# A change to a kernel

A Trainium2 kernel in raw Bass for eight cores. Each change is traced through the code before it is run; then its result is given, and at the end why.

## The inputs

From the reference program:

~~~python
kernel_name = 'mk_seq_preln_d1_jaxref_1024_5deb16'
def setup_inputs(seed: int = 0):
    np.random.seed(seed)
    _w = jnp.asarray
    def _L0_attn_setup():
        import jax, jax.numpy as jnp
        import numpy as np
        HEAD_SIZE = 64
        key = jax.random.key(seed)
        ks = jax.random.split(key, 5)
        B, N, D, H, E, O = (2, 2048, 1024, 16, HEAD_SIZE, 1024)
        return {'query': jax.random.normal(ks[0], (B, N, D), dtype=jnp.float32), 'Wq': jax.random.normal(ks[1], (H, D, E), dtype=jnp.float32) / np.sqrt(D), 'Wk': jax.random.normal(ks[2], (H, D, E), dtype=jnp.float32) / np.sqrt(D), 'Wv': jax.random.normal(ks[3], (H, D, E), dtype=jnp.float32) / np.sqrt(D), 'Wp': jax.random.normal(ks[4], (H * E, O), dtype=jnp.float32) / np.sqrt(H * E), 'bp': jnp.zeros((O,), dtype=jnp.float32)}
    _L0_attn_in = _L0_attn_setup()
    def _L0_ffn_setup():
        import jax, jax.numpy as jnp
        import numpy as np
        THRESHOLD = 0.1
        key = jax.random.key(seed)
        k1, k2, k3 = jax.random.split(key, 3)
        B, S, D, E = (4, 4096, 1024, 8)
        inputs = jax.random.normal(k1, (B, S, D), dtype=jnp.float32)
        gate_w = jax.random.normal(k2, (D, E), dtype=jnp.float32) * 0.02
        gate_b = jnp.zeros((E,), dtype=jnp.float32)
        expert_w = jax.random.normal(k3, (E, D, D), dtype=jnp.float32) * 0.02
        expert_b = jnp.zeros((E, D), dtype=jnp.float32)
        return {'inputs': inputs, 'gate_w': gate_w, 'gate_b': gate_b, 'expert_w': expert_w, 'expert_b': expert_b}
    _L0_ffn_in = _L0_ffn_setup()
    _d = {
        "L0_attn_query": _L0_attn_in["query"],
        "L0_attn_Wq": _L0_attn_in["Wq"],
        "L0_attn_Wk": _L0_attn_in["Wk"],
        "L0_attn_Wv": _L0_attn_in["Wv"],
        "L0_attn_Wp": _L0_attn_in["Wp"],
        "L0_attn_bp": _L0_attn_in["bp"],
        "L0_ffn_gate_w": _L0_ffn_in["gate_w"],
        "L0_ffn_gate_b": _L0_ffn_in["gate_b"],
        "L0_ffn_expert_w": _L0_ffn_in["expert_w"],
        "L0_ffn_expert_b": _L0_ffn_in["expert_b"],
    }
    _x0 = _d["L0_attn_query"]
    _d["L0_attn_query"] = jax.random.normal(jax.random.fold_in(jax.random.key(seed), 1), (4, 4096, 1024), dtype=_x0.dtype)
    del _x0
    return _d
~~~

## The kernel

This version passes the check below. Parts that the changes do not touch are left out, as marked.

~~~python
import numpy as np
from contextlib import ExitStack
import concourse.bass as bass
import concourse.mybir as mybir
from concourse.bass_utils import run_bass_kernel_spmd
F32 = mybir.dt.float32
BF16 = mybir.dt.bfloat16
AF = mybir.ActivationFunctionType
ALU = mybir.AluOpType
AX = mybir.AxisListType.X
CFG_FULL = dict(D=1024, H=16, NSEQ=4096, QH=2048, NE=8)
def build_program(cfg):
    D, H, NSEQ, QH, NE = (cfg[k] for k in ("D", "H", "NSEQ", "QH", "NE"))
    DC = D // 128
    NP = H // 2
    NT = QH // 128
    TB = 512
    NTB = NSEQ // TB
    NQB = QH // TB
    NCH = NSEQ // 128
    NB = NP * NQB
    NS = NB * NCH
    NTASK = NE * 2
    NOST = 4
    NEST = 4
    nc = bass.Bass(trn_type="TRN2", target_bir_lowering=False)
    def dram_in(name, shape):
        return nc.dram_tensor(name, shape, F32, kind="ExternalInput").ap()
# ... lines 29 to 39 left out
    y = nc.dram_tensor("y", [QH, D], F32, kind="ExternalOutput").ap()
    Kd = nc.dram_tensor("Kd", [NP, 128, 2, NSEQ], BF16, kind="Internal").ap()
    Qd = nc.dram_tensor("Qd", [NP, 128, 2, QH], BF16, kind="Internal").ap()
    Vd = nc.dram_tensor("Vd", [NP, 128, NCH, 256], BF16, kind="Internal").ap()
    es = ExitStack()
    with es:
        def sb(name, shape, dt=F32):
            return es.enter_context(nc.sbuf_tensor(name, shape, dt))
# ... lines 48 to 51 left out
        rec = sb("rec", [128, 8])
# ... lines 53 to 64 left out
        K1 = 1024
        def at(name, off, shape, dt=F32):
            return nc.alloc_sbuf_tensor_at(name, shape, dt, offset=base + off)
        VW = 130
        kb = [at("kb%d" % i, 65 * K1 // 2 * i, [128, 2 * NSEQ], BF16) for i in range(2)]
        vb = [at("vb%d" % i, 65 * K1 // 2 * i + 16 * K1, [128, NCH * 2 * VW], BF16) for i in range(2)]
        qb_ = [at("qb%d" % i, 65 * K1 + 2 * K1 * i, [128, 2 * TB], BF16) for i in range(3)]
        pb = [at("pb%d" % i, 71 * K1 + 6 * K1 * i, [128, 2048], BF16) for i in range(4)]
        pl = [at("pl%d" % i, 75 * K1 + 6 * K1 * i, [128, 1024], BF16) for i in range(4)]
        ev = at("ev", 95 * K1, [128, 8 * 129])
        onr = at("onr", 99 * K1 + 512, [128, TB])
        wpst = at("wpst", 101 * K1 + 512, [128, TB])
        oh = at("oh", 104 * K1, [128, NP * QH], BF16)
        ol = at("ol", 136 * K1, [128, NP * QH], BF16)
        wph = at("wph", 168 * K1, [128, DC * D], BF16)
        wpl = at("wpl", 184 * K1, [128, DC * D], BF16)
        wkh = at("wkh", 32 * K1 + 512, [128, DC * D], BF16)
        wkl = at("wkl", 48 * K1 + 512, [128, DC * D], BF16)
# ... lines 83 to 91 left out
        WPLACE = (184, 188, 16, 20, 24, 28)
        wst = [at("wst%d" % i, o * K1, [128, D]) for i, o in enumerate(WPLACE)]
        NW = len(WPLACE)
# ... lines 95 to 106 left out
        sT = at("sT", 194 * K1, [128, NT * 128], BF16)
        xh2 = at("xh2", 104 * K1, [128, DC * QH], BF16)
        xl2 = at("xl2", 136 * K1, [128, DC * QH], BF16)
        def psum(on, name, w):
            return on.enter_context(nc.psum_tensor(name, [128, w], F32))
        with ExitStack() as e1:
            psG = [psum(e1, "psG%d" % i, 512) for i in range(4)]
            psT = [psum(e1, "psT%d" % i, 1024) for i in range(2)]
        with ExitStack() as e1:
            psO = [psum(e1, "psO%d" % i, 512) for i in range(3)]
            psR = psum(e1, "psR", 512)
            psS = [psum(e1, "psS%d" % i, 1024) for i in range(2)]
        with ExitStack() as e1:
            psX = psum(e1, "psX", 1024)
            psM = psum(e1, "psM", 512)
            psE = psum(e1, "psE", 512)
            psP = [psum(e1, "psP%d" % i, 1024) for i in range(2)]
        def sm(name):
            return es.enter_context(nc.semaphore(name))
        tTr, tG, tS, tP, tB, tPj, tGm, tSt, tBe, tY = (
            sm(n) for n in ("tTr", "tG", "tS", "tP", "tB", "tPj", "tGm", "tSt", "tBe", "tY"))
        aRs, aHi, aW, aG, aE, aV, aO, aWp, aGe, aSc, aEw, aBp, aBe = (
            sm(n) for n in ("aRs", "aHi", "aW", "aG", "aE", "aV", "aO", "aWp", "aGe", "aSc", "aEw", "aBp", "aBe"))
        vIn, vSt, vLn, vLo, vW, vG, vP, vV, vN, vO, vWp, vOn = (
            sm(n) for n in ("vIn", "vSt", "vLn", "vLo", "vW", "vG", "vP", "vV", "vN", "vO", "vWp", "vOn"))
        vX, vZ, vS, vSh, vBp, vBk, vBe, vEw, vY = (
            sm(n) for n in ("vX", "vZ", "vS", "vSh", "vBp", "vBk", "vBe", "vEw", "vY"))
        dC, dP0, dP7, dBp, dBe, dO, dWp = (sm(n) for n in ("dC", "dP0", "dP7", "dBp", "dBe", "dO", "dWp"))
        dI = sm("dI")
        dXp = [sm("dXp%d" % i) for i in range(4)]
        dX = [sm("dX%d" % i) for i in range(2)]
        dW = [sm("dW%d" % i) for i in range(NW)]
        dS = [sm("dS%d" % i) for i in range(NOST)]
        dKV = [sm("dKV%d" % i) for i in range(2)]
        dQ = [sm("dQ%d" % i) for i in range(3)]
        dR = [sm("dR%d" % i) for i in range(2)]
        dE = [sm("dE%d" % i) for i in range(NEST)]
        block = es.enter_context(nc.Block())
        def gens(tb):
            out = [("k", p) for p in range(NP)]
            if tb < NQB:
                out += [("q", p) for p in range(NP)]
            return out + [("v", (h, t)) for h in range(2) for t in range(4)]
        def first_gen(tb):
            return 24 * min(tb, NQB) + 16 * max(tb - NQB, 0)
        NG = first_gen(NTB)
        NLN = NSEQ // 128
        def side(tb, j):
            i = j - 8 if tb == 0 else j
            return (4 * (tb + 1) + i // 4, i % 4) if tb + 1 < NTB and 0 <= i < 16 else (None, None)
        def weight_chunks(tb, j):
            if tb > 0 or j < 4 or j >= 16:
                return range(0)
            return range(2 * j, 2 * j + 2) if j < 8 else range(j + 8, j + 9)
        def x_place(L):
            if L < 4:
                return xpro[L], dXp[L], 16
            return xst[L % 2], dX[L % 2], 16 * ((L - 4) // 2 + 1)
        WSRC = [wk] * 8 + [wq] * 8 + [wv] * 8
        WHI = [wkh] * 8 + [wqh] * 8 + [wvh] * 8
        WLO = [wkl] * 8 + [wql] * 8 + [wvl] * 8
        def wcols(q):
            c = q % 8
            return slice(c * D, (c + 1) * D)
        def xt_half(buf, L, h):
            return bass.AP(buf[(L // 4) % 2], h * 4 * TB + (L % 4) * 128, [[DC * TB, 128], [TB, 4], [1, 128]])
        def x2_half(buf, t, h):
            return bass.AP(buf, h * 4 * QH + t * 128, [[DC * QH, 128], [QH, 4], [1, 128]])
        def out_parts(g, kind):
            o = ost[g % NOST]
            if kind == "v":
                return tuple(bass.AP(o, z, [[2 * TB, 128], [128, 8], [1, 64]]) for z in (64, 0))
            return o[:, 0:TB], o[:, TB:2 * TB]
        def ph(b, s, t):
            i = s * TB + t * 128
            return pb[b][:, 2 * i + 1:2 * (i + 128):2]
        def regions():
            return [(r // 2, r % 2, r // 3, r % 3 * 129) for r in range(8)]
        def values_of(b, c0, c1):
            return bass.AP(vb[b], c0 * 2 * VW, [[NCH * 2 * VW, 128], [VW, 2 * (c1 - c0)], [1, 128]])
        BW = (387, 387, 258)
        def steps_after(B):
            return (B + 1) * NCH
        def sync_prog(e):
            def x_tile(L):
                x, sem, _ = x_place(L)
                if L >= 6:
                    e.wait_ge(vLn, L - 1)
                e.dma_start(x[:, :], xin[L * 128:(L + 1) * 128, :]).then_inc(sem, 16)
            def w_chunk(q):
                c = q % 8
                if q >= NW:
                    e.wait_ge(vW, q - NW + 1)
                e.dma_start(wst[q % NW][:, :], WSRC[q][c * 128:(c + 1) * 128, :]).then_inc(dW[q % NW], 16)
            x_tile(0)
# ... lines 202 to 214 left out
            def first_pair(tb, sem):
                e.dma_start(kb[0][:, :].rearrange("p (z n) -> p z n", z=2)[:, :, tb * TB:(tb + 1) * TB],
                            Kd[0, :, :, tb * TB:(tb + 1) * TB]).then_inc(sem, 16)
                e.dma_start(values_of(0, tb * 4, tb * 4 + 4),
                            Vd[0, :, tb * 4:(tb + 1) * 4, :].rearrange("p c (h f) -> p (c h) f", h=2)).then_inc(sem, 16)
            def stored(g):
                for s in range(NOST):
                    n = (g - s) // NOST + 1
                    if n > 0:
                        e.wait_ge(dS[s], 16 * n)
            def q_block(B):
                p, qb = divmod(B, NQB)
                b = B % 3
                if B >= 3:
                    e.wait_ge(tS, (B - 2) * NCH)
                e.dma_start(qb_[b][:, :].rearrange("p (z n) -> p z n", z=2),
                            Qd[p, :, :, qb * TB:(qb + 1) * TB]).then_inc(dQ[b], 16)
            for tb in range(NTB):
                g0 = first_gen(tb)
                for j, (kind, k) in enumerate(gens(tb)):
                    g = g0 + j
                    L, phase = side(tb, j)
                    if phase == 2 and L + 1 < NLN:
                        x_tile(L + 1)
                    for q in weight_chunks(tb, j):
                        if q + NW < len(WSRC):
                            w_chunk(q + NW)
                    e.wait_ge(vG, g + 1)
                    o = ost[g % NOST]
                    if kind == "v":
# ... lines 245 to 265 left out
            for B in range(NB):
                p, qb = divmod(B, NQB)
                if qb == 0 and p + 1 < NP:
                    if p == 0:
                        e.wait_ge(tG, NG)
                    else:
                        e.wait_ge(tP, NQB * NCH * p)
                    e.dma_start(kb[(p + 1) % 2][:, :].rearrange("p (z n) -> p z n", z=2),
                                Kd[p + 1, :, :, :]).then_inc(dKV[(p + 1) % 2], 16)
                    e.dma_start(values_of((p + 1) % 2, 0, NCH),
                                Vd[p + 1, :, :, :].rearrange("p c (h f) -> p (c h) f", h=2)).then_inc(dKV[(p + 1) % 2], 16)
                if B + 2 < NB:
                    q_block(B + 2)
                if 8 <= B < 24:
                    i = B - 8
                    if i >= 1:
                        e.wait_ge(vWp, i)
                    c, h = divmod(i, 2)
                    e.dma_start(wpst[:, :], wp[c * 128:(c + 1) * 128, h * TB:(h + 1) * TB]).then_inc(dWp, 16)
            def res_tile(t):
                e.dma_start(acc[:, t * D:(t + 1) * D], xin[t * 128:(t + 1) * 128, :]).then_inc(dR[t // 8], 16)
            e.wait_ge(tP, NQB * NCH * (NP - 1))
            for t in range(8):
                res_tile(t)
            e.wait_ge(tP, NS)
            for t in range(8, NT):
                res_tile(t)
            def expert_chunk(ti, c):
                ei, h = divmod(ti, 2)
                n = ti * DC + c
                if n >= NEST:
                    e.wait_ge(vEw, n - NEST + 1)
                e.dma_start(est[n % NEST][:, :], we[ei, c * 128:(c + 1) * 128, h * TB:(h + 1) * TB]).then_inc(dE[n % NEST], 16)
# ... lines 299 to 315 left out
        def y_tile(e, ti, t):
            h = ti % 2
            e.wait_ge(vY, ti * NT + t + 1)
            e.dma_start(y[t * 128:(t + 1) * 128, h * TB:(h + 1) * TB],
                        acc[:, t * D + h * TB:t * D + (h + 1) * TB]).then_inc(dO, 16)
        def tensor_prog(e):
            def mm3(out, lh, ll, rh, rl, start, stop):
                e.matmul(out, lh, rh, start=start, stop=False)
                e.matmul(out, lh, rl, start=False, stop=False)
                return e.matmul(out, ll, rh, start=False, stop=stop)
            def transposes(L):
                e.wait_ge(vLn, L + 1)
                if L >= 2:
                    e.wait_ge(vLo, 2 * (L - 1))
                for h in range(2):
                    for j in range(4):
                        c = h * 4 + j
                        r = e.transpose(psT[L % 2][:, c * 128:(c + 1) * 128],
                                        lnx[L % 2][:, c * 128:(c + 1) * 128], ident[:, :])
                    r.then_inc(tTr, 1)
            def project(tb, j, kind, k):
# ... lines 337 to 339 left out
                if g >= 4:
                    e.wait_ge(vG, g - 3)
                if j == 0 and tb > 0:
                    e.wait_ge(vLo, 8 * (tb + 1))
                for c in range(DC):
                    if tb == 0 and j in (8, 16):
                        e.wait_ge(vW, j + c + 1)
                    if kind == "v":
                        h, t = k
# ... lines 349 to 357 left out
            def first_keys():
                e.wait_ge(vLo, 8)
                for c in range(DC):
                    e.wait_ge(vW, c + 1)
                    xs = slice(c * TB, (c + 1) * TB)
                    for p in range(4):
                        ws = slice(c * D + p * 128, c * D + (p + 1) * 128)
                        r = mm3(psG[p][:, :], wkh[:, ws], wkl[:, ws], xth[0][:, xs], xtl[0][:, xs],
                                c == 0, c == DC - 1)
                        if c == DC - 1:
                            r.then_inc(tG, 1)
# ... lines 369 to 376 left out
                    L, phase = side(tb, j)
                    if phase == 2:
                        transposes(L)
            def scores(n):
                B, c = divmod(n, NCH)
                p, qb = divmod(B, NQB)
                if n >= 2:
                    e.wait_ge(aE, n - 1)
                if c == 0:
                    e.wait_ge(dQ[B % 3], 16 * (B // 3 + 1))
                    if qb == 0:
                        if p == 0:
                            e.wait_ge(dP0, 32 * (NTB - 1))
                        else:
                            e.wait_ge(dKV[p % 2], 32 * ((p - 1) // 2 + 1) if p % 2 else 32 * (p // 2))
                if n == NCH - 4:
                    e.wait_ge(dP7, 32)
                k, q = kb[p % 2], qb_[B % 3]
                for i, (zk, zq) in enumerate(((0, 0), (0, 1), (1, 0))):
                    for s in range(2):
                        rows = slice(64 * s, 64 * s + 64)
                        r = e.matmul(psS[n % 2][:, s * 512:(s + 1) * 512],
                                     k[rows, zk * NSEQ + c * 128:zk * NSEQ + (c + 1) * 128],
                                     q[rows, zq * TB:(zq + 1) * TB], start=(i == 0), stop=(i == 2))
                r.then_inc(tS, 1)
            def values(n):
                B, c = divmod(n, NCH)
                v = vb[(B // NQB) % 2]
                b = n % 4
                e.wait_ge(vP, n + 1)
                if n == 0:
                    e.wait_ge(vG, NG)
                    e.wait_ge(vOn, 1)
                if c == 0 and B == NQB:
                    e.wait_ge(vOn, 2)
                for t, s, bank, col in regions():
                    if c == 0 and B >= 1 and col == 0:
                        if bank < 2:
                            e.wait_ge(aV, 2 * (B - 1) + bank + 1)
                        else:
                            e.wait_ge(vV, B)
                    o = (2 * c + s) * VW
                    i = s * TB + t * 128
                    e.matmul(psO[bank][:, col:col + 129], ph(b, s, t), v[:, o:o + 129],
                             start=(c == 0 and col == 0), stop=False)
                    r = e.matmul(psO[bank][:, col + 64:col + 129], pl[b][:, i:i + 128], v[:, o + 64:o + 129],
                                 start=False, stop=(c == NCH - 1 and col + 129 == BW[bank]))
                r.then_inc(tP, 1)
            def turn(B):
                e.wait_ge(vN, 2 * (B + 1))
                if B >= 1:
                    e.wait_ge(vO, 2 * B)
                for t in range(4):
                    r = e.transpose(psR[:, t * 128:(t + 1) * 128], onr[:, t * 128:(t + 1) * 128], ident[:, :])
                r.then_inc(tB, 1)
            for k in range(NS // 2):
                scores(2 * k)
                scores(2 * k + 1)
                B, r = divmod(2 * k, NCH)
                if r == 12 and B >= 1:
                    turn(B - 1)
                if k >= 1:
                    values(2 * k - 2)
                    values(2 * k - 1)
            values(NS - 2)
            values(NS - 1)
            turn(NB - 1)
            def project_out(t):
                ps = psP[t % 2]
                if t >= 2:
                    e.wait_ge(vX, t - 1)
                else:
                    e.wait_ge(aE, NS)
                if t == 0:
                    e.wait_ge(vWp, 16)
                if t % 4 == 0:
                    e.wait_ge(vO, 2 * (NB - NQB + t // 4 + 1))
                for p in range(NP):
                    os = slice(p * QH + t * 128, p * QH + (t + 1) * 128)
                    for h in range(2):
                        ws = slice(p * D + h * TB, p * D + (h + 1) * TB)
                        mm3(ps[:, h * TB:(h + 1) * TB], oh[:, os], ol[:, os], wph[:, ws], wpl[:, ws],
                            p == 0, False)
                for h in range(2):
                    r = e.matmul(ps[:, h * TB:(h + 1) * TB], onesk[:, :], bpk[:, h * TB:(h + 1) * TB],
                                 start=False, stop=True)
                r.then_inc(tPj, 1)
            def transposes2(t):
                L = NLN + t
                e.wait_ge(vLn, L + 1)
                if t >= 1:
                    e.wait_ge(vLo, 2 * L)
                else:
                    e.wait_ge(aV, 2 * NB)
                for h in range(2):
                    for j in range(4):
                        c = h * 4 + j
                        r = e.transpose(psX[:, c * 128:(c + 1) * 128], ln2[t % 2][:, c * 128:(c + 1) * 128],
                                        ident[:, :])
                    r.then_inc(tTr, 1)
            def gate(t):
                e.wait_ge(vLo, 2 * (NLN + t + 1))
                if t == 0:
                    e.wait_ge(vV, NB)
                for c in range(DC):
                    xs = slice(c * QH + t * 128, c * QH + (t + 1) * 128)
                    r = mm3(psM[:, t * NE:(t + 1) * NE], xh2[:, xs], xl2[:, xs], gwh[:, c * NE:(c + 1) * NE],
                            gwl[:, c * NE:(c + 1) * NE], c == 0, c == DC - 1)
                r.then_inc(tGm, 1)
            def gates_turned(t):
                if t == 0:
                    e.wait_ge(vSh, 1)
                    e.wait_ge(vO, 2 * NB)
                if t >= 2:
                    e.wait_ge(aSc, t - 1)
                e.matmul((psM, psE)[t % 2][:, 128:256], s128[:, t * 128:(t + 1) * 128],
                         identb[:, :], start=True, stop=True).then_inc(tSt, 1)
            def expert_bias(h, t):
                n = h * NT + t
                if n == 0:
                    e.wait_ge(aSc, NT)
                    e.wait_ge(vBk, 2)
                else:
                    e.wait_ge(vBe, n)
                e.matmul(psE[:, :], sT[:, t * 128:(t + 1) * 128], bek[:, h * TB:(h + 1) * TB],
                         start=True, stop=True).then_inc(tBe, 1)
            def expert_tile(ti, t):
# ... lines 504 to 512 left out
                if ti == 0:
                    e.wait_ge(vLo, 2 * (NLN + t + 1))
                for c in range(DC):
                    xs = slice(c * QH + t * 128, c * QH + (t + 1) * 128)
# ... lines 517 to 535 left out
        def scalar_prog(a):
            def root(L):
                a.wait_ge(vSt, L + 1)
                a.activation(stats[:, 3:4], stats[:, 2:3], AF.Sqrt).then_inc(aRs, 1)
            def upper(L):
                for h in range(2):
                    a.wait_ge(tTr, 2 * L + h + 1)
                    a.copy(xt_half(xth, L, h), psT[L % 2][:, h * 512:(h + 1) * 512]).then_inc(aHi, 1)
            def weight(q):
                a.wait_ge(dW[q % NW], 16 * (q // NW + 1))
                a.copy(WHI[q][:, wcols(q)], wst[q % NW][:, :]).then_inc(aW, 1)
            def small_upper():
                a.wait_ge(dC, 32)
                a.copy(gwh[:, :], gstg[:, :]).then_inc(aBp, 1)
                a.copy(identb[:, :], ident[:, :]).then_inc(aBp, 1)
                a.wait_ge(dBp, 32)
                for r in (0, 32):
                    a.copy(bph[r:r + 1, :], bp32[r:r + 1, :]).then_inc(aBp, 1)
            a.wait_ge(dI, 16)
            for L in range(4):
# ... lines 556 to 561 left out
            for tb in range(NTB):
                for j, (kind, k) in enumerate(gens(tb)):
# ... lines 564 to 571 left out
                    if kind == "v":
                        src = src.rearrange("t (p f) -> t p f", p=8)
                    a.copy(hi, src).then_inc(aG, 1)
                    if tb == 1 and j == 2:
                        small_upper()
# ... lines 577 to 579 left out
                    elif phase == 3:
                        if j == 3 and tb >= 1:
                            a.wait_ge(tG, first_gen(tb))
                        upper(L)
            def expo(n):
                a.wait_ge(tS, n + 1)
                if n >= 4:
                    a.wait_ge(tP, n - 3)
                a.activation(pb[n % 4].bitcast(F32)[:, :], psS[n % 2][:, :], AF.Exp,
                             bias=negs[:, 0:1], scale=0.125).then_inc(aE, 1)
            def take_out(B):
                a.wait_ge(tP, steps_after(B))
                if B >= 1:
                    a.wait_ge(vN, 2 * B)
                for i in range(2):
                    a.copy(ev[:, i * 387:(i + 1) * 387], psO[i][:, 0:387]).then_inc(aV, 1)
            def out_upper(B):
                p, qb = divmod(B, NQB)
                a.wait_ge(tB, B + 1)
                a.copy(oh[:, p * QH + qb * TB:p * QH + (qb + 1) * TB], psR[:, :]).then_inc(aO, 1)
            def proj_weight(i):
                c, h = divmod(i, 2)
                a.wait_ge(dWp, 16 * (i + 1))
                a.copy(wph[:, c * D + h * TB:c * D + (h + 1) * TB], wpst[:, :]).then_inc(aWp, 1)
            a.wait_ge(vIn, 1)
            for n in range(NS):
                B, c = divmod(n, NCH)
                expo(n)
                if B >= 1 and c == 1:
                    take_out(B - 1)
                if B >= 1 and c == 14:
                    out_upper(B - 1)
                if 8 <= B < 24 and c == 24:
                    proj_weight(B - 8)
            take_out(NB - 1)
            out_upper(NB - 1)
            def upper2(t):
                for h in range(2):
                    a.wait_ge(tTr, 2 * (NLN + t) + h + 1)
                    if h == 0:
                        a.wait_ge(tPj, t + 1)
                    a.copy(x2_half(xh2, t, h), psX[:, h * 512:(h + 1) * 512]).then_inc(aHi, 1)
            def gate_exp():
                a.wait_ge(vZ, 1)
                a.activation(gex[:, :], gkp[:, :], AF.Exp).then_inc(aGe, 1)
            def gates_out(t):
                a.wait_ge(tSt, t + 1)
                a.copy(sT[:, t * 128:(t + 1) * 128],
                       (psM, psE)[t % 2][:, 128:256]).then_inc(aSc, 1)
            def bias_upper():
                a.wait_ge(dBe, 48)
                a.wait_ge(vBk, 1)
                for r in (0, 32, 64):
                    a.copy(bek[r:r + NE, :], be32[r:r + NE, :]).then_inc(aBe, 1)
            def expert_weight(ti, c):
                n = ti * DC + c
                sl = ti % 2
                a.wait_ge(dE[n % NEST], 16 * (n // NEST + 1))
                if c == 0:
                    if ti == 0:
                        a.wait_ge(tP, NS)
                    elif ti == 1:
                        a.wait_ge(tPj, NT)
                    else:
                        a.wait_ge(tY, NT * (ti - 1))
                a.copy(weh[sl][:, c * TB:(c + 1) * TB], est[n % NEST][:, :]).then_inc(aEw, 1)
            for i in range(NT + 1):
                if i < NT:
# ... lines 648 to 663 left out
        def vector_prog(v):
            def statistics(L, x):
                for h in range(2):
                    v.bn_stats(bst[:, 6 * h:6 * h + 6], x[:, h * 512:(h + 1) * 512])
                v.drain()
                v.bn_aggr(stats[:, 0:2], bst[:, :])
                v.drain()
                v.tensor_add(stats[:, 4:5], stats[:, 1:2], eps[:, :])
                v.drain()
                v.reciprocal(stats[:, 2:3], stats[:, 4:5]).then_inc(vSt, 1)
            def normalize(L, x, out):
                v.wait_ge(aRs, L + 1)
                v.scalar_tensor_tensor(stats[:, 5:6], stats[:, 0:1], -1.0, stats[:, 3:4], ALU.mult, ALU.mult)
                v.drain()
                v.tensor_scalar(out, x, stats[:, 3:4], stats[:, 5:6], ALU.mult, ALU.add).then_inc(vLn, 1)
            def stats_x(L):
                x, sem, there = x_place(L)
                v.wait_ge(sem, there)
                v.drain()
                statistics(L, x[:, :])
            def norm_x(L):
                if L >= 2:
                    v.wait_ge(tTr, 2 * (L - 1))
                normalize(L, x_place(L)[0][:, :], lnx[L % 2][:, :])
            def lower(L):
                for h in range(2):
                    v.wait_ge(aHi, 2 * L + h + 1)
                    v.tensor_tensor(xt_half(xtl, L, h), psT[L % 2][:, h * 512:(h + 1) * 512],
                                    xt_half(xth, L, h), ALU.subtract).then_inc(vLo, 1)
            def weight(q):
                v.wait_ge(aW, q + 1)
                v.tensor_tensor(WLO[q][:, wcols(q)], wst[q % NW][:, :], WHI[q][:, wcols(q)],
                                ALU.subtract).then_inc(vW, 1)
            v.memset(eps[:, :], 1e-5)
            v.memset(negs[:, :], -16.0)
            v.memset(onesk[:, :], 1.0)
            v.memset(bpk[:, :], 0.0).then_inc(vIn, 1)
            def small_lower():
                v.wait_ge(aBp, 4)
                v.tensor_tensor(gwl[:, :], gstg[:, :], gwh[:, :], ALU.subtract)
                v.drain()
                v.tensor_copy(bpk[0:1, :], bph[0:1, :])
                v.tensor_tensor(bpk[32:33, :], bp32[32:33, :], bph[32:33, :], ALU.subtract).then_inc(vBp, 1)
                v.drain()
                v.memset(bass.AP(vb[0], 128, [[NCH * 2 * VW, 128], [VW, 2 * NCH], [1, 1]]), 1.0).then_inc(vOn, 1)
            stats_x(0)
            norm_x(0)
# ... lines 711 to 724 left out
            for tb in range(NTB):
                for j, (kind, k) in enumerate(gens(tb)):
# ... lines 727 to 733 left out
                    v.wait_ge(aG, g + 1)
                    v.tensor_tensor(lo, src, hi, ALU.subtract).then_inc(vG, 1)
                    if tb == 1 and j == 2:
                        small_lower()
                    L, phase = side(tb, j)
                    if phase == 0:
                        stats_x(L)
                    elif phase == 1:
                        norm_x(L)
                    elif phase == 3:
                        lower(L)
            def split(n):
                b = n % 4
                v.wait_ge(aE, n + 1)
                v.tensor_tensor(pl[b][:, :], pb[b].bitcast(F32)[:, :], pb[b][:, 1:2048:2],
                                ALU.subtract).then_inc(vP, 1)
            def take_out(B):
                v.wait_ge(tP, steps_after(B))
                v.tensor_copy(ev[:, 774:1032], psO[2][:, 0:258]).then_inc(vV, 1)
            def part(i, o):
                return bass.AP(ev, i * 4 * 129 + o, [[8 * 129, 128], [129, 4], [1, 64]])
            def block_half(i):
                return onr[:, i * 256:(i + 1) * 256].rearrange("p (r f) -> p r f", r=4)
            def add_parts(B, i):
                if i == 0:
                    v.wait_ge(aV, 2 * (B + 1))
                    if B >= 1:
                        v.wait_ge(tB, B)
                    v.drain()
                    v.reciprocal(rec[:, :], bass.AP(ev, 128, [[8 * 129, 128], [129, 8], [1, 1]]))
                v.tensor_tensor(block_half(i), part(i, 0), part(i, 64), ALU.add)
            def scale_out(B, i):
                v.drain()
                v.tensor_tensor(block_half(i), block_half(i),
                                bass.AP(rec, i * 4, [[8, 128], [1, 4], [0, 64]]), ALU.mult).then_inc(vN, 1)
            def out_lower(B, i):
                p, qb = divmod(B, NQB)
                o = p * QH + qb * TB + i * 256
                v.wait_ge(aO, B + 1)
                v.tensor_tensor(ol[:, o:o + 256], psR[:, i * 256:(i + 1) * 256], oh[:, o:o + 256],
                                ALU.subtract).then_inc(vO, 1)
            def proj_weight(i):
                c, h = divmod(i, 2)
                ws = slice(c * D + h * TB, c * D + (h + 1) * TB)
                v.wait_ge(aWp, i + 1)
                v.tensor_tensor(wpl[:, ws], wpst[:, :], wph[:, ws], ALU.subtract).then_inc(vWp, 1)
            v.wait_ge(tG, NG)
            v.memset(bass.AP(vb[1], 128, [[NCH * 2 * VW, 128], [VW, 2 * NCH], [1, 1]]), 1.0).then_inc(vOn, 1)
            for n in range(NS):
                B, c = divmod(n, NCH)
                split(n)
                if B >= 1:
                    if c == 1:
                        take_out(B - 1)
                    if c in (3, 5):
                        add_parts(B - 1, c // 5)
                    if c in (7, 9):
                        scale_out(B - 1, c // 9)
                    if c in (16, 18):
                        out_lower(B - 1, c // 18)
                if 8 <= B < 24 and c == 25:
                    proj_weight(B - 8)
            take_out(NB - 1)
            for i in range(2):
                add_parts(NB - 1, i)
            for i in range(2):
                scale_out(NB - 1, i)
            for i in range(2):
                out_lower(NB - 1, i)
            def add_proj(t):
                o = acc[:, t * D:(t + 1) * D]
                if t % 8 == 0:
                    v.wait_ge(dR[t // 8], 16 * 8)
                v.wait_ge(tPj, t + 1)
                v.tensor_tensor(o, o, psP[t % 2][:, :], ALU.add).then_inc(vX, 1)
            def lower2(t):
                for h in range(2):
                    v.wait_ge(aHi, 2 * (NLN + t) + h + 1)
                    v.tensor_tensor(x2_half(xl2, t, h), psX[:, h * 512:(h + 1) * 512], x2_half(xh2, t, h),
                                    ALU.subtract).then_inc(vLo, 1)
            def by_tile(x, k=0):
                return bass.AP(x, k * NT, [[4 * NT, 128], [1, NT], [0, NE]])
            def grid(x):
                return x[:, :].rearrange("p (t g) -> p t g", t=NT)
            def gate_logits():
                v.wait_ge(tGm, NT)
                v.tensor_tensor(grid(gkp), psM[:, 0:NT * NE].rearrange("p (t g) -> p t g", t=NT),
                                bass.AP(gbr, 0, [[NE, 128], [0, NT], [1, NE]]), ALU.add)
                v.drain()
                v.reduce_max(gsm[:, 0:NT], grid(gkp), axis=AX)
                v.drain()
                v.tensor_tensor(grid(gkp), grid(gkp), by_tile(gsm), ALU.subtract).then_inc(vZ, 1)
# ... lines 826 to 842 left out
            def gate_parts():
                def part(r):
                    return bass.AP(s128, r, [[NT * 128, 128], [128, NT], [1, NE]])
                v.tensor_copy(part(0), grid(s_all))
                v.tensor_copy(part(32), grid(s_all))
                v.drain()
                v.tensor_tensor(part(64), grid(s_all), part(0), ALU.subtract).then_inc(vSh, 1)
            def bias_lower():
                v.wait_ge(aBe, 3)
                v.tensor_tensor(bek[32:32 + NE, :], be32[32:32 + NE, :], bek[32:32 + NE, :],
                                ALU.subtract).then_inc(vBk, 1)
            def add_expert_bias(h, t):
                n = h * NT + t
                o = acc[:, t * D + h * TB:t * D + (h + 1) * TB]
                v.wait_ge(tBe, n + 1)
                v.drain()
                v.tensor_tensor(o, o, psE[:, :], ALU.add).then_inc(vBe, 1)
            def expert_weight(ti, c):
                n = ti * DC + c
                sl = ti % 2
                v.wait_ge(aEw, n + 1)
                v.tensor_tensor(wel[sl][:, c * TB:(c + 1) * TB], est[n % NEST][:, :],
                                weh[sl][:, c * TB:(c + 1) * TB], ALU.subtract).then_inc(vEw, 1)
            def add_expert(ti, t):
                ei, h = divmod(ti, 2)
                n = ti * NT + t
                o = acc[:, t * D + h * TB:t * D + (h + 1) * TB]
                v.wait_ge(tY, n + 1)
                v.scalar_tensor_tensor(o, psP[(n // 2) % 2][:, (n % 2) * 512:(n % 2 + 1) * 512],
                                       s_all[:, t * NE + ei:t * NE + ei + 1], o,
                                       ALU.mult, ALU.add).then_inc(vY, 1)
            for i in range(NT + 1):
                if i < NT:
# ... lines 876 to 906 left out
def _prep_inputs(cfg, L0_attn_query, Wq, Wk, Wv, Wp, bp, gate_w, gate_b,
                 expert_w, expert_b):
    D, H, NSEQ, QH, NE = (cfg["D"], cfg["H"], cfg["NSEQ"], cfg["QH"], cfg["NE"])
    NP = H // 2
    x = np.ascontiguousarray(np.asarray(L0_attn_query, dtype=np.float32))
    B = x.shape[0]
# ... lines 913 to 946 left out
def kernel(L0_attn_query, L0_attn_Wq, L0_attn_Wk, L0_attn_Wv, L0_attn_Wp,
# ... lines 948 to 955 left out
    B, NSEQ, D, QH = 4, cfg["NSEQ"], cfg["D"], cfg["QH"]
# ... lines 957 to 962 left out
~~~

## The check

Each version is built for the chip and then run in the instruction-level simulator with its race detector on. The run must end, and the outputs must be finite and agree with the reference within bounds. A version can fail by a data race, a semaphore race, a deadlock, NaN or inf, wrong values, a read of memory that it has not written, or a refusal by the build. The simulator fills memory that was never written with NaN and refuses most reads of bytes that still belong to an earlier tile.

## Change 1, to the kernel above

~~~diff
--- before.py
+++ after.py
@@ -68,12 +68,13 @@
         VW = 130
         kb = [at("kb%d" % i, 65 * K1 // 2 * i, [128, 2 * NSEQ], BF16) for i in range(2)]
         vb = [at("vb%d" % i, 65 * K1 // 2 * i + 16 * K1, [128, NCH * 2 * VW], BF16) for i in range(2)]
-        qb_ = [at("qb%d" % i, 65 * K1 + 2 * K1 * i, [128, 2 * TB], BF16) for i in range(3)]
-        pb = [at("pb%d" % i, 71 * K1 + 6 * K1 * i, [128, 2048], BF16) for i in range(4)]
-        pl = [at("pl%d" % i, 75 * K1 + 6 * K1 * i, [128, 1024], BF16) for i in range(4)]
-        ev = at("ev", 95 * K1, [128, 8 * 129])
-        onr = at("onr", 99 * K1 + 512, [128, TB])
-        wpst = at("wpst", 101 * K1 + 512, [128, TB])
+        qb_ = [at("qb%d" % i, 65 * K1 + 2 * K1 * i, [128, 2 * TB], BF16) for i in range(2)]
+        NPB = 5
+        pb = [at("pb%d" % i, 69 * K1 + 6 * K1 * i, [128, 2048], BF16) for i in range(NPB)]
+        pl = [at("pl%d" % i, 73 * K1 + 6 * K1 * i, [128, 1024], BF16) for i in range(NPB)]
+        ev = at("ev", 99 * K1, [128, 8 * 65])
+        onr = at("onr", 101 * K1 + 256, [128, TB])
+        wpst = at("wpst", 202 * K1, [128, TB])
         oh = at("oh", 104 * K1, [128, NP * QH], BF16)
         ol = at("ol", 136 * K1, [128, NP * QH], BF16)
         wph = at("wph", 168 * K1, [128, DC * D], BF16)
@@ -113,9 +114,10 @@
             psG = [psum(e1, "psG%d" % i, 512) for i in range(4)]
             psT = [psum(e1, "psT%d" % i, 1024) for i in range(2)]
         with ExitStack() as e1:
-            psO = [psum(e1, "psO%d" % i, 512) for i in range(3)]
-            psR = psum(e1, "psR", 512)
-            psS = [psum(e1, "psS%d" % i, 1024) for i in range(2)]
+            psO = [psum(e1, "psO%d" % i, 512) for i in range(2)]
+            psS2 = psum(e1, "psS2", 1024)
+            psS = [psum(e1, "psS%d" % i, 1024) for i in range(2)] + [psS2]
+            psR = psS2
         with ExitStack() as e1:
             psX = psum(e1, "psX", 1024)
             psM = psum(e1, "psM", 512)
@@ -127,8 +129,8 @@
             sm(n) for n in ("tTr", "tG", "tS", "tP", "tB", "tPj", "tGm", "tSt", "tBe", "tY"))
         aRs, aHi, aW, aG, aE, aV, aO, aWp, aGe, aSc, aEw, aBp, aBe = (
             sm(n) for n in ("aRs", "aHi", "aW", "aG", "aE", "aV", "aO", "aWp", "aGe", "aSc", "aEw", "aBp", "aBe"))
-        vIn, vSt, vLn, vLo, vW, vG, vP, vV, vN, vO, vWp, vOn = (
-            sm(n) for n in ("vIn", "vSt", "vLn", "vLo", "vW", "vG", "vP", "vV", "vN", "vO", "vWp", "vOn"))
+        vIn, vSt, vLn, vLo, vW, vG, vP, vN, vO, vWp, vOn = (
+            sm(n) for n in ("vIn", "vSt", "vLn", "vLo", "vW", "vG", "vP", "vN", "vO", "vWp", "vOn"))
         vX, vZ, vS, vSh, vBp, vBk, vBe, vEw, vY = (
             sm(n) for n in ("vX", "vZ", "vS", "vSh", "vBp", "vBk", "vBe", "vEw", "vY"))
         dC, dP0, dP7, dBp, dBe, dO, dWp = (sm(n) for n in ("dC", "dP0", "dP7", "dBp", "dBe", "dO", "dWp"))
@@ -138,7 +140,7 @@
         dW = [sm("dW%d" % i) for i in range(NW)]
         dS = [sm("dS%d" % i) for i in range(NOST)]
         dKV = [sm("dKV%d" % i) for i in range(2)]
-        dQ = [sm("dQ%d" % i) for i in range(3)]
+        dQ = [sm("dQ%d" % i) for i in range(2)]
         dR = [sm("dR%d" % i) for i in range(2)]
         dE = [sm("dE%d" % i) for i in range(NEST)]
         block = es.enter_context(nc.Block())
@@ -181,10 +183,18 @@
             i = s * TB + t * 128
             return pb[b][:, 2 * i + 1:2 * (i + 128):2]
         def regions():
-            return [(r // 2, r % 2, r // 3, r % 3 * 129) for r in range(8)]
+            return [(r // 2, r % 2, r // 4, r % 4 * 65) for r in range(8)]
         def values_of(b, c0, c1):
             return bass.AP(vb[b], c0 * 2 * VW, [[NCH * 2 * VW, 128], [VW, 2 * (c1 - c0)], [1, 128]])
-        BW = (387, 387, 258)
+        BATCH = (3, 3, 3, 3, 2, 3, 3, 3, 3, 3, 3)
+        TURN = 4
+        start = [sum(BATCH[:i]) for i in range(len(BATCH))]
+        place = [i for w in BATCH for i in range(w)]
+        def last_user(n):
+            for m in range(n - 1, max(n - 6, -1), -1):
+                if place[m % NCH] == place[n % NCH]:
+                    return m
+            return None
         def steps_after(B):
             return (B + 1) * NCH
         def sync_prog(e):
@@ -224,9 +234,9 @@
                         e.wait_ge(dS[s], 16 * n)
             def q_block(B):
                 p, qb = divmod(B, NQB)
-                b = B % 3
-                if B >= 3:
-                    e.wait_ge(tS, (B - 2) * NCH)
+                b = B % 2
+                if B >= 2:
+                    e.wait_ge(tS, (B - 1) * NCH)
                 e.dma_start(qb_[b][:, :].rearrange("p (z n) -> p z n", z=2),
                             Qd[p, :, :, qb * TB:(qb + 1) * TB]).then_inc(dQ[b], 16)
             for tb in range(NTB):
@@ -274,14 +284,14 @@
                                 Kd[p + 1, :, :, :]).then_inc(dKV[(p + 1) % 2], 16)
                     e.dma_start(values_of((p + 1) % 2, 0, NCH),
                                 Vd[p + 1, :, :, :].rearrange("p c (h f) -> p (c h) f", h=2)).then_inc(dKV[(p + 1) % 2], 16)
-                if B + 2 < NB:
-                    q_block(B + 2)
                 if 8 <= B < 24:
                     i = B - 8
                     if i >= 1:
                         e.wait_ge(vWp, i)
                     c, h = divmod(i, 2)
                     e.dma_start(wpst[:, :], wp[c * 128:(c + 1) * 128, h * TB:(h + 1) * TB]).then_inc(dWp, 16)
+                if B + 2 < NB:
+                    q_block(B + 2)
             def res_tile(t):
                 e.dma_start(acc[:, t * D:(t + 1) * D], xin[t * 128:(t + 1) * 128, :]).then_inc(dR[t // 8], 16)
             e.wait_ge(tP, NQB * NCH * (NP - 1))
@@ -380,10 +390,15 @@
             def scores(n):
                 B, c = divmod(n, NCH)
                 p, qb = divmod(B, NQB)
-                if n >= 2:
-                    e.wait_ge(aE, n - 1)
+                m = last_user(n)
+                if m is not None:
+                    e.wait_ge(aE, m + 1)
+                if n == 2:
+                    e.wait_ge(vG, NG)
+                if B >= 1 and c == start[TURN + 1] + 2:
+                    e.wait_ge(vO, 2 * B)
                 if c == 0:
-                    e.wait_ge(dQ[B % 3], 16 * (B // 3 + 1))
+                    e.wait_ge(dQ[B % 2], 16 * (B // 2 + 1))
                     if qb == 0:
                         if p == 0:
                             e.wait_ge(dP0, 32 * (NTB - 1))
@@ -391,18 +406,18 @@
                             e.wait_ge(dKV[p % 2], 32 * ((p - 1) // 2 + 1) if p % 2 else 32 * (p // 2))
                 if n == NCH - 4:
                     e.wait_ge(dP7, 32)
-                k, q = kb[p % 2], qb_[B % 3]
+                k, q = kb[p % 2], qb_[B % 2]
                 for i, (zk, zq) in enumerate(((0, 0), (0, 1), (1, 0))):
                     for s in range(2):
                         rows = slice(64 * s, 64 * s + 64)
-                        r = e.matmul(psS[n % 2][:, s * 512:(s + 1) * 512],
+                        r = e.matmul(psS[place[c]][:, s * 512:(s + 1) * 512],
                                      k[rows, zk * NSEQ + c * 128:zk * NSEQ + (c + 1) * 128],
                                      q[rows, zq * TB:(zq + 1) * TB], start=(i == 0), stop=(i == 2))
                 r.then_inc(tS, 1)
             def values(n):
                 B, c = divmod(n, NCH)
                 v = vb[(B // NQB) % 2]
-                b = n % 4
+                b = n % NPB
                 e.wait_ge(vP, n + 1)
                 if n == 0:
                     e.wait_ge(vG, NG)
@@ -411,35 +426,34 @@
                     e.wait_ge(vOn, 2)
                 for t, s, bank, col in regions():
                     if c == 0 and B >= 1 and col == 0:
-                        if bank < 2:
-                            e.wait_ge(aV, 2 * (B - 1) + bank + 1)
-                        else:
-                            e.wait_ge(vV, B)
+                        e.wait_ge(aV, 2 * (B - 1) + bank + 1)
                     o = (2 * c + s) * VW
                     i = s * TB + t * 128
-                    e.matmul(psO[bank][:, col:col + 129], ph(b, s, t), v[:, o:o + 129],
+                    e.matmul(psO[bank][:, col:col + 65], ph(b, s, t), v[:, o + 64:o + 129],
                              start=(c == 0 and col == 0), stop=False)
-                    r = e.matmul(psO[bank][:, col + 64:col + 129], pl[b][:, i:i + 128], v[:, o + 64:o + 129],
-                                 start=False, stop=(c == NCH - 1 and col + 129 == BW[bank]))
+                    e.matmul(psO[bank][:, col:col + 64], ph(b, s, t), v[:, o:o + 64],
+                             start=False, stop=False)
+                    r = e.matmul(psO[bank][:, col:col + 65], pl[b][:, i:i + 128], v[:, o + 64:o + 129],
+                                 start=False, stop=(c == NCH - 1 and col == 195))
                 r.then_inc(tP, 1)
             def turn(B):
                 e.wait_ge(vN, 2 * (B + 1))
-                if B >= 1:
-                    e.wait_ge(vO, 2 * B)
+                e.wait_ge(aE, min((B + 1) * NCH + start[TURN], NS))
                 for t in range(4):
                     r = e.transpose(psR[:, t * 128:(t + 1) * 128], onr[:, t * 128:(t + 1) * 128], ident[:, :])
                 r.then_inc(tB, 1)
-            for k in range(NS // 2):
-                scores(2 * k)
-                scores(2 * k + 1)
-                B, r = divmod(2 * k, NCH)
-                if r == 12 and B >= 1:
-                    turn(B - 1)
-                if k >= 1:
-                    values(2 * k - 2)
-                    values(2 * k - 1)
-            values(NS - 2)
-            values(NS - 1)
+            for B in range(NB):
+                for i, w in enumerate(BATCH):
+                    n = B * NCH + start[i]
+                    for m in range(n, n + w):
+                        scores(m)
+                    if i == TURN and B >= 1:
+                        turn(B - 1)
+                    if n > 0:
+                        for m in range(n - BATCH[i - 1], n):
+                            values(m)
+            for m in range(NS - BATCH[-1], NS):
+                values(m)
             turn(NB - 1)
             def project_out(t):
                 ps = psP[t % 2]
@@ -477,7 +491,7 @@
             def gate(t):
                 e.wait_ge(vLo, 2 * (NLN + t + 1))
                 if t == 0:
-                    e.wait_ge(vV, NB)
+                    e.wait_ge(vO, 2 * NB)
                 for c in range(DC):
                     xs = slice(c * QH + t * 128, c * QH + (t + 1) * 128)
                     r = mm3(psM[:, t * NE:(t + 1) * NE], xh2[:, xs], xl2[:, xs], gwh[:, c * NE:(c + 1) * NE],
@@ -583,20 +597,20 @@
                         upper(L)
             def expo(n):
                 a.wait_ge(tS, n + 1)
-                if n >= 4:
-                    a.wait_ge(tP, n - 3)
-                a.activation(pb[n % 4].bitcast(F32)[:, :], psS[n % 2][:, :], AF.Exp,
+                if n >= NPB:
+                    a.wait_ge(tP, n - NPB + 1)
+                a.activation(pb[n % NPB].bitcast(F32)[:, :], psS[place[n % NCH]][:, :], AF.Exp,
                              bias=negs[:, 0:1], scale=0.125).then_inc(aE, 1)
             def take_out(B):
                 a.wait_ge(tP, steps_after(B))
                 if B >= 1:
                     a.wait_ge(vN, 2 * B)
                 for i in range(2):
-                    a.copy(ev[:, i * 387:(i + 1) * 387], psO[i][:, 0:387]).then_inc(aV, 1)
+                    a.copy(ev[:, i * 260:(i + 1) * 260], psO[i][:, 0:260]).then_inc(aV, 1)
             def out_upper(B):
                 p, qb = divmod(B, NQB)
                 a.wait_ge(tB, B + 1)
-                a.copy(oh[:, p * QH + qb * TB:p * QH + (qb + 1) * TB], psR[:, :]).then_inc(aO, 1)
+                a.copy(oh[:, p * QH + qb * TB:p * QH + (qb + 1) * TB], psR[:, 0:TB]).then_inc(aO, 1)
             def proj_weight(i):
                 c, h = divmod(i, 2)
                 a.wait_ge(dWp, 16 * (i + 1))
@@ -605,9 +619,9 @@
             for n in range(NS):
                 B, c = divmod(n, NCH)
                 expo(n)
-                if B >= 1 and c == 1:
+                if B >= 1 and c == BATCH[0] - 1:
                     take_out(B - 1)
-                if B >= 1 and c == 14:
+                if B >= 1 and c == start[TURN] + 1:
                     out_upper(B - 1)
                 if 8 <= B < 24 and c == 24:
                     proj_weight(B - 8)
@@ -743,28 +757,19 @@
                     elif phase == 3:
                         lower(L)
             def split(n):
-                b = n % 4
+                b = n % NPB
                 v.wait_ge(aE, n + 1)
                 v.tensor_tensor(pl[b][:, :], pb[b].bitcast(F32)[:, :], pb[b][:, 1:2048:2],
                                 ALU.subtract).then_inc(vP, 1)
-            def take_out(B):
-                v.wait_ge(tP, steps_after(B))
-                v.tensor_copy(ev[:, 774:1032], psO[2][:, 0:258]).then_inc(vV, 1)
-            def part(i, o):
-                return bass.AP(ev, i * 4 * 129 + o, [[8 * 129, 128], [129, 4], [1, 64]])
-            def block_half(i):
-                return onr[:, i * 256:(i + 1) * 256].rearrange("p (r f) -> p r f", r=4)
-            def add_parts(B, i):
+            def scale_out(B, i):
                 if i == 0:
                     v.wait_ge(aV, 2 * (B + 1))
                     if B >= 1:
                         v.wait_ge(tB, B)
+                    v.reciprocal(rec[:, :], bass.AP(ev, 64, [[8 * 65, 128], [65, 8], [1, 1]]))
                     v.drain()
-                    v.reciprocal(rec[:, :], bass.AP(ev, 128, [[8 * 129, 128], [129, 8], [1, 1]]))
-                v.tensor_tensor(block_half(i), part(i, 0), part(i, 64), ALU.add)
-            def scale_out(B, i):
-                v.drain()
-                v.tensor_tensor(block_half(i), block_half(i),
+                v.tensor_tensor(onr[:, i * 256:(i + 1) * 256].rearrange("p (r f) -> p r f", r=4),
+                                bass.AP(ev, i * 260, [[8 * 65, 128], [65, 4], [1, 64]]),
                                 bass.AP(rec, i * 4, [[8, 128], [1, 4], [0, 64]]), ALU.mult).then_inc(vN, 1)
             def out_lower(B, i):
                 p, qb = divmod(B, NQB)
@@ -783,19 +788,13 @@
                 B, c = divmod(n, NCH)
                 split(n)
                 if B >= 1:
-                    if c == 1:
-                        take_out(B - 1)
-                    if c in (3, 5):
-                        add_parts(B - 1, c // 5)
-                    if c in (7, 9):
-                        scale_out(B - 1, c // 9)
-                    if c in (16, 18):
-                        out_lower(B - 1, c // 18)
+                    if c in (5, 8):
+                        scale_out(B - 1, c // 8)
+                    if c == start[TURN] + 1:
+                        for i in range(2):
+                            out_lower(B - 1, i)
                 if 8 <= B < 24 and c == 25:
                     proj_weight(B - 8)
-            take_out(NB - 1)
-            for i in range(2):
-                add_parts(NB - 1, i)
             for i in range(2):
                 scale_out(NB - 1, i)
             for i in range(2):
~~~

### Trace

1. The diff, in order.
 - SBUF map: `qb_` goes from 3 to 2 slots; `pb`/`pl` go from 4 to 5 (`NPB`) starting at 69K/73K; `ev` shrinks to 8*65 at 99K; `onr` moves to 101K+256 and `wpst` to 202K.
 - PSUM: `psO` goes from 3 to 2, a third score buffer `psS2` is added, and `psR = psS2`.
 - Semaphores: `vV` goes, and `dQ` has 2.
 - Helpers: `regions` uses 4 per bank, stride 65; `BATCH`, `TURN`, `start`, `place`, `last_user` are new.
 - Sync: the `q_block` wait changes, and the wp load comes before it.
 - Tensor: `scores` waits, `values` with three matmuls, `turn` wait, batched loop, `gate` wait.
 - Scalar: `expo` slots, `take_out` widths, `out_upper` trigger.
 - Vector: `take_out` and `add_parts` go; `scale_out` reads `ev` directly; both `out_lower` halves run at c=15.

2. SBUF bytes. `qb_` covers 65K to 69K. `pb4` is at 69+24=93K to 97K and `pl4` at 97K to 99K. `ev` runs 101376 to 103456, `onr` 103680 to 105728, and `oh` starts at 106496. `vb1` ends at 48.5K+16640 B = 64.75K. These do not touch. `wpst` at 202K to 204K clears `wpl` (168+16+16 = 200K). What else sits there, the value of `base`, and the phase-one buffers under 65K to 104K are in left-out lines; no total can be formed.

3. PSUM banks. The new phase allocates psO0=0, psO1=1, psS2=2-3, psS0=4-5, psS1=6-7: eight banks. Phase one had psG0-3 in 0-3 and psT in 4-7. Could `scores(2)` hit psG2/psG3 still being read? `if n == 2: e.wait_ge(vG, NG)` waits for the last vector read of psG, which itself follows the scalar copy. psO0/1 are first written in `values(0)`, after the same wait. Buffers 0 and 1 keep their banks.

4. `place`. BATCH sums to 12+2+18 = 32. `start` is 0,3,6,9,12,14,17,20,23,26,29. Places run 0,1,2 four times, then 0,1 (c=12,13), then 0,1,2 again. For c=14 the last user is c=12. For c=16 it is c=11, five back; `range(n - 1, max(n - 6, -1), -1)` reaches n-5, so it is found. Across blocks c=0 finds c=29. Thus every score overwrite waits for its expo by `aE, m + 1`.

5. psR inside psS2. `turn(B-1)` is issued in batch 4 of block B and waits aE >= 32B+12, so expo c=11, the last reader of psS2, is done. The next writer is c=16 = `start[5]+2`, with `vO, 2 * B`: both `out_lower(B-1)` halves are done, and each waited on aO. The removed `vO` wait in `turn` is covered there, the next turn being later on the same in-order PE. For the last block the aE bound is `min(..., NS)` = NS.

6. Can the c=16 wait deadlock? It needs `out_lower` after split(15), hence expo(15), hence scores(15), issued just before scores(16). expo(15) needs tP of values(10), issued in iteration i=4 with batch 3. `out_upper` follows expo(15) and needs tB from the turn in i=4. All are earlier on the PE queue, so the chain closes. turn in i=4 needs expo(11), which needs values(6); values through c=8 were issued in i=3. It also needs vN 2B from `scale_out` at c=8, whose expo(8) needs values(3). It clears.

7. The general batch loop. Scores(m), m <= n+2, wait on expo(m-3), which waits values(m-8) <= n-6; already issued are values through n-4. Then values(n-1) needs expo(n-1), which needs values(n-6), also issued. At a block start, `take_out(B-1)` after expo c=2 waits tP 32B. values c=29..31 of the old block follow scores 0..2 in i=0, so it completes, and values c=0 in i=1 waits aV per bank. No cycle appears.

8. Slots with NPB=5. expo(n) waits tP >= n-4, meaning values(n-5) is done; that values waited vP, so split(n-5) finished reading. `pl` is rewritten only after aE n+1, which carries that order. Would `pb4` land on a phase-one buffer still being stored? expo(4) follows scores(4), behind the vG NG wait, so engine users of phase one are done. A DMA reader under 93K to 99K depends on left-out placements.

9. Accumulation. VW=130 holds low at 0..63, high at 64..127, one at 128, as `out_parts` offsets (64, 0) give. The first matmul, start at col 0, clears the bank's bits as the Trainium skill's PSUM page describes, and writes 65 columns of ph*(high, one). The second adds ph*low to columns 0..63, the third pl*(high, one). Regions at 65, 130, 195 find clear bits and overwrite. Column 64 is the denominator. The sum equals the old two halves added later. The last column is 260 <= 512.

10. Vector tail. `ev` offset 64, step 65, count 8 gives denominators in region order; half i reads offset i*260, four regions of 64. `reciprocal` reads `ev` after aV 2(B+1). Does the missing drain race on `rec`? The wait tB >= B means turn(B-1) ran, which waited vN 2B, so the earlier `rec` reads finished. A drain follows `reciprocal` before the multiply. `take_out` rewrites `ev` only after vN 2B.

11. Sync. `q_block(B)` waits tS (B-1)*32, the end of block B-2, the previous owner of slot B%2; dQ[B%2] reaches 16*(B//2+1). A q_block before the wp load would hold wpst until block B ended while scalar `proj_weight` waits at c=24; the moved lines issue wp first. vWp i comes from block B-1 at c=25, whose q was loaded earlier. No cycle. The initial q loads are in left-out lines.

12. Phase three. psX (banks 0-1) waits aV 2NB, and vector no longer reads psO. psM (2) waits vO 2NB in `gate`; psE (3) waits it in `gates_turned`, and vO 2NB implies aE NS through the last turn. psP (4-7) waits aE NS. Names `vV`, `BW`, `psO[2]` are gone from the printed uses.

13. Forecast: no fault follows from the printed lines. The riskiest access is the transposes into psS2 as psR, closed by the aE wait in `turn` and `e.wait_ge(vO, 2 * B)` at c=16. The remaining doubt is the hidden placement under `pb4`, `pb0` and `wpst`.

Verdict before the run: it passes the check (chance of passing: 78 in 100).

### Result

The version passed the check. It also gave the right result on a Trainium2 chip.

## Why change 1 passed

A near version deadlocked:

~~~text
DeadlockException: Deadlock detected!
simulate(): machine quiescent with 5 timeline(s) still parked — deadlock:
  Core 0: PE waits for ACT, ACT waits for SP, SP waits for PE.
  Core 0: PE is stuck at I-14452 (EventSemaphore, just before kernel.py:413): aE (Sem114) is 281 and must be >= 282. ACT I-48030 (Activation, kernel.py:602) would add 1, but comes 4 instructions after I-48026, where ACT is stuck; 742 more instructions would add to it.
[cut]
~~~

From that version to this one:

~~~diff
--- before.py
+++ after.py
@@ -285,6 +285,4 @@
                     e.dma_start(values_of((p + 1) % 2, 0, NCH),
                                 Vd[p + 1, :, :, :].rearrange("p c (h f) -> p (c h) f", h=2)).then_inc(dKV[(p + 1) % 2], 16)
-                if B + 2 < NB:
-                    q_block(B + 2)
                 if 8 <= B < 24:
                     i = B - 8
@@ -293,4 +291,6 @@
                     c, h = divmod(i, 2)
                     e.dma_start(wpst[:, :], wp[c * 128:(c + 1) * 128, h * TB:(h + 1) * TB]).then_inc(dWp, 16)
+                if B + 2 < NB:
+                    q_block(B + 2)
             def res_tile(t):
                 e.dma_start(acc[:, t * D:(t + 1) * D], xin[t * 128:(t + 1) * 128, :]).then_inc(dR[t // 8], 16)
~~~

The place most open to breaking is the sync queue at blocks 8 to 23. With two query slots, `e.wait_ge(tS, (B - 1) * NCH)` makes `q_block(10)`, issued in iteration 8, wait for tS 288, the end of block 8. That queue runs in order, so anything after that wait is held for the whole block.

The near version put `q_block(B + 2)` before the `wpst` load. ACT finished 25 expos of block 8 (8*32+25 = 281, the printed aE) and then stood in `proj_weight(0)` at c=24, on `dWp` 16: that wait, its copy and the two waits of expo(281) are the 4 instructions from I-48026 up to the printed activation, and `dWp` is the only one of these waits that SP feeds. PE's `scores(284)` reuses the buffer of step 281, so it waits for aE 282, the printed value; tS stays at 284. SP waits for 288 and never issues the load. That is the printed cycle PE, ACT, SP.

In the passing version the load precedes the wait, so `dWp` arrives during block 8. Its own `vWp` wait is met by block B-1's `proj_weight` at c=25. In the earlier kernel the old order was safe: three slots and `(B - 2) * NCH` asked `q_block(10)` only for tS 256, the end of block 7. The rule, from the code and the message: a wait on an in-order queue must not need a step that needs a later entry of that queue.

The trace in hindsight. The forecast was right. Step 11 decided it: it saw that `q_block` first would hold the load while `proj_weight` waits at c=24, which is the near version's deadlock.

Step 1 is false in "both `out_lower` halves run at c=15": `start[TURN] + 1` is 12+1 = 13. Step 6 repeats it in "`out_lower` after split(15)" and "`out_upper` follows expo(15)": both follow step 13, and expo(13) needs values(8), issued in i=3. Its no-cycle finding still holds. Step 7's "wait on expo(m-3)" does not hold in the batch after the short one: c=14 and c=15 wait on expo(m-2) and c=16 on expo(m-5); its bound of values n-6 still covers them.

Steps 2, 8 and 11 left phase-one placements, `base` and the first query loads to left-out lines; the run showed no failure there.

To carry over. When a buffer loses a slot, recompute the wait before its refill and check what stands behind that wait on the same in-order queue: no consumer needed to satisfy it may depend on a later entry there.
